# A change to a kernel

A Trainium2 kernel in Tile for eight cores. Each change is traced through the code before it is run; then its result is given, and at the end why.

## The inputs

From the reference program:

~~~python
kernel_name = 'mk_seq_postln_d1_jaxref_r8_88bb48'
~~~

The reference program's inputs, by name, type and shape, before any split over the cores:

~~~text
L0_attn_X: bfloat16 [8, 256, 256]
L0_attn_ln_g: bfloat16 [256]
L0_attn_ln_b: bfloat16 [256]
L0_attn_Wq: bfloat16 [256, 256]
L0_attn_bq: bfloat16 [256]
L0_attn_Wk: bfloat16 [256, 256]
L0_attn_bk: bfloat16 [256]
L0_attn_Wv: bfloat16 [256, 256]
L0_attn_bv: bfloat16 [256]
L0_attn_Wo: bfloat16 [256, 256]
L0_attn_bo: bfloat16 [256]
L0_ffn_gate_w: bfloat16 [64, 256]
L0_ffn_gate_up_proj: bfloat16 [64, 256, 192]
L0_ffn_down_proj: bfloat16 [64, 96, 256]
L0_ffn_shared_gate_w: bfloat16 [192, 256]
L0_ffn_shared_up_w: bfloat16 [192, 256]
L0_ffn_shared_down_w: bfloat16 [256, 192]
~~~

## The kernel

This version passes the check below.

~~~python
import numpy as np
import ml_dtypes
import concourse.bass as bass
from concourse import mybir
BF = mybir.dt.bfloat16
F32 = mybir.dt.float32
F16 = mybir.dt.float16
F32R = mybir.dt.float32r
ALU = mybir.AluOpType
ACTF = mybir.ActivationFunctionType
AX = mybir.AxisListType
CORES = ("core_a", "core_b", "hbm")
EPS = 1e-5
E, CAP, I = 64, 64, 96
EG = 8
def input_shard_spec():
    return {"L0_attn_X": (CORES, None, None), "L0_ffn_gate_up_proj": (CORES, None, None), "L0_ffn_down_proj": (CORES, None, None)}
def _consts():
    a = np.zeros((128, 520), np.float32)
    p = np.arange(128)[:, None]
    f = np.arange(128)[None, :]
    a[:, 0:128] = p == f
    a[:, 128:256] = 1.0
    a[:, 256:384] = np.where(f > p, -1e30, 0.0)
    a[:, 384:512] = np.where(f < p, -1e30, 0.0)
    q = np.arange(128)
    a[:, 512] = (q // 16) % 2 == 0
    a[:, 513] = (q // 16) % 2 == 1
    a[:, 514:516] = 0.25 * a[:, 512:514]
    a[:, 516] = q % 32 == 16
    a[:, 517] = q % 32 == 0
    c = np.zeros((128, 800), np.float32)
    c[:, 0:512] = np.tile(np.repeat(np.arange(64) + 1, 2), 4)[None, :]
    c[:, 512:640] = p < f
    c[:, 640:768] = (p % 8 == f % 8) & (p // 8 < f // 8)
    c[:, 768] = np.arange(128) // 2 + 1
    c[:, 769] = np.arange(128) % 2 == 0
    c[:, 770] = np.arange(128) % 2 == 1
    c[:8, 776:784] = np.arange(8)[:, None] < np.arange(8)[None, :]
    return a.astype(ml_dtypes.bfloat16), c.astype(ml_dtypes.bfloat16)
def kernel(tc, ins, outs):
    nc = tc.nc
    out = outs[0]
    sp, act, dve, pool, pe = nc.sync, nc.scalar, nc.vector, nc.gpsimd, nc.tensor
    ca, cc_ = _consts()
    cadram = nc.inline_tensor(ca, name="kca")
    ccdram = nc.inline_tensor(cc_, name="kcc")
    scr = nc.dram_tensor("pos_scr", [E, 256], BF)
    from contextlib import ExitStack
    with ExitStack() as st:
        sb = st.enter_context(tc.sbuf_pool(name="sb", bufs=1))
        pst = ExitStack()
        ps = pst.enter_context(tc.psum_pool(name="ps", bufs=1))
        st.enter_context(tc.manual_schedule())
        def T(shape, dt, name, **kw):
            return sb.tile(shape, dt, name=name, **kw)
        def PA(k, name):
            return ps.tile([128, 1024], F32, name=name, tag=f"A{k}")
        def PB(k, name):
            return ps.tile([128, 2, 512], F32, name=name, tag=f"B{k}")
        x = T([128, 2, 256], BF, "x")
        sp.dma_start(out=x[:], in_=ins["L0_attn_X"][0].rearrange("(i p) d -> p i d", p=128))
        ca_ = T([128, 520], BF, "ca")
        act.dma_start(out=ca_[:], in_=cadram[:, :])
        ident, ones, maskneg, maskT = (ca_[:, i * 128:(i + 1) * 128] for i in range(4))
        rows = T([1, 6, 256], BF, "rows")
        W = {n: T([128, 2, 256], F32R, n) for n in ("Wq", "Wk", "Wv", "Wo")}
        def ldrow(q, i, n):
            q.dma_start(out=rows[:, i, :], in_=ins["L0_attn_" + n][:].unsqueeze(0))
        def ldw(n):
            pool.dma_start(out=W[n][:], in_=ins["L0_attn_" + n][:, :].rearrange("(k p) d -> p k d", p=128))
        ldrow(sp, 0, "ln_g")
        ldrow(sp, 1, "ln_b")
        warm = T([128, 256], BF, "warm")
        dve.memset(warm[:], 1.0)
        eps_w = T([1, 1], F32, "eps_w")
        dve.memset(eps_w[:], 0.0)
        act.activation(out=eps_w[:], in_=eps_w[:], func=ACTF.Exp)
        ldrow(sp, 4, "bq")
        ldrow(sp, 5, "bk")
        ldrow(sp, 2, "bv")
        ldrow(sp, 3, "bo")
        gw = T([64, 256], BF, "gw")
        sp.dma_start(out=gw[:], in_=ins["L0_ffn_gate_w"][:, :])
        cst = T([128, 800], BF, "cst")
        sp.dma_start(out=cst[:], in_=ccdram[:, :])
        iota, U, Lmat = cst[:, 0:512], cst[:, 512:640], cst[:, 640:768]
        sg = T([96, 2, 256], BF, "sg")
        sp.dma_start(out=sg[:], in_=ins["L0_ffn_shared_gate_w"][:, :].rearrange("(k p) d -> p k d", p=96))
        su = T([96, 2, 256], BF, "su")
        sp.dma_start(out=su[:], in_=ins["L0_ffn_shared_up_w"][:, :].rearrange("(k p) d -> p k d", p=96))
        sd = T([128, 2, 192], BF, "sd")
        sp.dma_start(out=sd[:], in_=ins["L0_ffn_shared_down_w"][:, :].rearrange("(k p) d -> p k d", p=128))
        wgu = T([128, 2 * EG * 192 + 32], BF, "wgu")
        for k in range(2):
            sp.dma_start(out=wgu[:, k * EG * 192:(k + 1) * EG * 192].rearrange("p (e f) -> p e f", e=EG),
                         in_=ins["L0_ffn_gate_up_proj"][:, k * 128:(k + 1) * 128, :].rearrange("e p f -> p e f"))
        wdn = T([96, EG, 256], BF, "wdn")
        sp.dma_start(out=wdn[:], in_=ins["L0_ffn_down_proj"][:, :, :].rearrange("e p f -> p e f"))
        xall = T([128, 8, 2, 256], BF, "xall")
        call = T([8, 64], BF, "call")
        mwall = T([128, 8, 16], BF, "mwall")
        eall = [T([128, 8, 2, 256], BF, f"eall{b}") for b in range(2)]
        fin = [T([128, 8, 256], BF, f"fin{i}") for i in range(2)]
        mhalf = T([128, 2], F32, "mhalf")
        pool.memset(mhalf[:], -0.5)
        pw = T([1, 1], F32, "pw")
        pool.memset(pw[:], 1.0)
        ldw("Wq")
        ldw("Wk")
        ldw("Wv")
        cc = st.enter_context(tc.collective(replica_groups=[list(range(8))], shared_outs=[xall[:], call[:], mwall[:], eall[0][:], eall[1][:], fin[0][:], fin[1][:]], sems=7))
        sem_x, sem_c, sem_m, sem_e0, sem_e1, *sem_f = cc.sems
        def warmup(tile, n):
            for _ in range(n):
                pe.matmul(tile, lhsT=warm[:, 0:128], rhs=warm[:], start=True, stop=True)
        def rstd(mv, rs):
            dve.tensor_scalar(out=mv[:, 1::2], in0=mv[:, 1::2], scalar1=EPS, scalar2=None, op0=ALU.add)
            pool.tensor_tensor(out=rs, in0=mv[:, 1::2], in1=mhalf[:, 0:rs.shape[-1]], op=ALU.pow)
        zt = []
        for k in range(2):
            zt.append(PA(k, f"zt{k}"))
        wu = PB(0, "wu")
        warmup(wu[:, 0, 0:256], 16)
        mv1 = T([128, 2, 2], F32, "mv1")
        rs1 = T([128, 2], F32, "rs1")
        z = [T([128, 256], F32R, f"z{i}") for i in range(2)]
        s6 = T([128, 2, 6], F32, "s6")
        for i in range(2):
            dve.bn_stats(out=s6[:, i], in_=x[:, i, :])
            dve.bn_aggr(out=mv1[:, i], in_=s6[:, i])
        rstd(mv1[:].rearrange("p i t -> p (i t)"), rs1[:])
        idf = T([128, 128], F32R, "idf")
        act.copy(out=idf[:], in_=ident)
        pcb = PB(1, "pc")
        pc = pcb[:, 0, :]
        cols = T([128, 12], F32, "cols")
        kcol = T([128, 6], F32, "kcol")
        dve.tensor_copy(out=kcol[:], in_=ca_[:, 512:518])
        def rowcols(c, i):
            for k in range(2):
                pe.matmul(pc[:, c + k:c + k + 1], lhsT=rows[:, i, k * 128:(k + 1) * 128], rhs=ones[0:1, 0:1], start=True, stop=True)
        for c, i in ((0, 0), (2, 1), (4, 4), (6, 5)):
            rowcols(c, i)
        warmup(wu[:, 0, 0:256], 8)
        dve.tensor_copy(out=cols[:, 0:4], in_=pc[:, 0:4])
        biq = T([128, 2], F32, "biq")
        bik = T([128, 2, 2], F32, "bik")
        dve.tensor_scalar(out=biq[:], in0=pc[:, 4:6], scalar1=0.25, scalar2=None, op0=ALU.mult)
        for r in range(2):
            dve.tensor_scalar(out=bik[:, r], in0=pc[:, 6:8], scalar1=kcol[:, r:r + 1], scalar2=None, op0=ALU.mult)
        dve.tensor_scalar(out=z[0][:], in0=x[:, 0, :], scalar1=mv1[:, 0, 0:1], scalar2=rs1[:, 0:1], op0=ALU.subtract, op1=ALU.mult)
        dve.tensor_scalar(out=z[1][:], in0=x[:, 1, :], scalar1=mv1[:, 1, 0:1], scalar2=rs1[:, 1:2], op0=ALU.subtract, op1=ALU.mult)
        xT = T([128, 2, 256], F32R, "xT")
        for i in range(2):
            for k in range(2):
                pe.transpose(zt[k][:, i * 128:(i + 1) * 128].bitcast(F32R), z[i][:, k * 128:(k + 1) * 128], idf[:])
        act.activation(out=xT[:, 0, :], in_=zt[0][:, 0:256], func=ACTF.Identity, scale=cols[:, 0:1], bias=cols[:, 2:3])
        dve.tensor_scalar(out=xT[:, 1, :], in0=zt[1][:, 0:256], scalar1=cols[:, 1:2], scalar2=cols[:, 3:4], op0=ALU.mult, op1=ALU.add)
        ldw("Wo")
        nmp = [T([128, 2, 128], BF, f"nmp{u}") for u in range(8)]
        for u in range(8):
            pool.memset(nmp[u][:], 0.0)
        QT = T([128, 2, 256], F32R, "QT")
        KT = [T([128, 256], F32R, f"KT{g}") for g in range(4)]
        P = [T([128, 4, 384], F16, f"P{g}") for g in range(4)]
        ntS = [T([128, 2, 128], BF, f"ntS{u}") for u in range(8)]
        va = T([128, 2, 16, 17], F16, "va")
        pool.memset(va[:, :, :, 16:17], 1.0)
        rot = {"A": 0, "B": 0}
        def nxt(l, name):
            t = (PA if l == "A" else PB)(rot[l] % 2, name)
            rot[l] += 1
            return t
        def proj(G):
            pq = nxt("B", "pq")
            for b, n_ in enumerate(("Wq", "Wk")):
                for k in range(2):
                    pe.matmul(pq[:, b, 0:256], lhsT=W[n_][:, k, 128 * G:128 * G + 128], rhs=xT[:, k, :], start=(k == 0), stop=(k == 1))
            act.activation(out=QT[:, G, :], in_=pq[:, 0, 0:256], func=ACTF.Identity, scale=0.25, bias=biq[:, G:G + 1])
            for r in range(2):
                if G == 0:
                    dve.tensor_scalar(out=KT[2 * G + r][:], in0=pq[:, 1, 0:256], scalar1=kcol[:, r:r + 1], scalar2=bik[:, r, G:G + 1], op0=ALU.mult, op1=ALU.add)
                else:
                    act.activation(out=KT[2 * G + r][:], in_=pq[:, 1, 0:256], func=ACTF.Identity, scale=kcol[:, r:r + 1], bias=bik[:, r, G:G + 1])
        def diag(s):
            return s.rearrange("p (a b) -> p a b", b=128)[:, 0::2, :]
        def masks(s, m, stop, fill=0):
            for n in range(fill or 2):
                jj = n % 2
                pe.matmul(diag(s[:, jj * 512:jj * 512 + 384]), lhsT=ident, rhs=m.unsqueeze(1).to_broadcast([128, 2, 128]), start=fill > 0, stop=stop)
        def rows_of(u, jj):
            return slice(64 * (u % 2) + 32 * jj, 64 * (u % 2) + 32 * jj + 32)
        def p1mm(s, u, c):
            g = u // 2
            for jj in range(2):
                r = rows_of(u, jj)
                cs = slice(jj * 512 + 128 * c, jj * 512 + 128 + 256 * c)
                pe.matmul(s[:, cs], lhsT=QT[r, g // 2, c * 128:(c + 1) * 128], rhs=KT[g][r, 0:128 + 128 * c], start=(c == 0), stop=False)
        def p2mm(s, u, c):
            g = u // 2
            for jj in range(2):
                r = rows_of(u, jj)
                cs = slice(jj * 512 + 256 * c, jj * 512 + 256 + 128 * c)
                pe.matmul(s[:, cs], lhsT=KT[g][r, c * 128:(c + 1) * 128], rhs=QT[r, g // 2, 128 * c:256], start=(c == 0), stop=False)
        def heads2(s, lo, hi_):
            return s[:, 0:768].rearrange("p (a b) -> p a b", b=128)[:, lo // 128::4, :] if hi_ - lo == 128 else s[:, 128:896].rearrange("p (a b) -> p a b", b=256)[:, 0::2, :]
        def rowmax(s, u):
            nv = nmp[u][:].rearrange("p i (j c) -> p i j c", j=4)
            j = 2 * (u % 2)
            for i, (lo, hi_) in enumerate(((0, 128), (128, 384))):
                dve.tensor_reduce(out=nv[:, i, j:j + 2, 0:1], in_=heads2(s, lo, hi_), axis=AX.X, op=ALU.max, negate=True)
        sa, sb_ = {}, {}
        def passes(first, second, fill=0):
            for u in second:
                sb_[u] = PB(u % 2, "s2").rearrange("p a b -> p (a b)")
            for u in first:
                sa[u] = nxt("A", "s1")
                if fill:
                    masks(sa[u], maskneg, True, fill)
            for c in range(2):
                for u in first:
                    p1mm(sa[u], u, c)
                for u in second:
                    p2mm(sb_[u], u, c)
            for u in second:
                submax(u)
            for u in first:
                masks(sa[u], maskneg, True)
            for u in second:
                masks(sb_[u], maskT, True)
            for u in first:
                rowmax(sa[u], u)
        def addmax(u, spare):
            nt = spare[:, 896:1024].bitcast(BF).rearrange("p (i q) -> p i q", i=2)
            for i in range(2):
                pe.transpose(nt[:, i, :], nmp[u][:, i, :], ident)
            r = slice(64 * (u % 2), 64 * (u % 2) + 64)
            act.copy(out=ntS[u][r], in_=nt[r])
        def submax(u):
            ss = sb_[u]
            for c in range(2):
                for jj in range(2):
                    r = rows_of(u, jj)
                    cs = slice(jj * 512 + 256 * c, jj * 512 + 256 + 128 * c)
                    pe.matmul(ss[:, cs], lhsT=ca_[r, 517:518].to_broadcast([32, 128]),
                              rhs=ntS[u][r].rearrange("p i q -> p (i q)")[:, 128 * c:256], start=False, stop=False)
        def expo(u):
            j = 2 * (u % 2)
            act.activation(out=P[u // 2][:, j:j + 2, :], in_=sb_[u].rearrange("p (a b) -> p a b", a=2)[:, :, 0:384], func=ACTF.Exp)
        def vproj():
            pv = nxt("B", "pv")
            for i in range(2):
                pvi = pv[:, i, 0:256]
                for k in range(2):
                    pe.matmul(pvi, lhsT=xT[:, k, i * 128:(i + 1) * 128], rhs=W["Wv"][:, k, :], start=(k == 0), stop=False)
                pe.matmul(pvi, lhsT=ones[0:1, :], rhs=rows[:, 2, :], start=False, stop=True)
            return pv, pv[:, :, 0:256].rearrange("p i (h d) -> p i h d", d=16)
        def attv(pa, g, i):
            for j in range(4):
                h = 8 * (g // 2) + 2 * j + g % 2
                src = ((0, 0),) if i == 0 else ((1, 0), (2, 1))
                o_ = pa[:, i * 512 + h * 17:i * 512 + h * 17 + 17]
                for n, (c, kt) in enumerate(src):
                    pe.matmul(o_, lhsT=P[g][:, j, c * 128:(c + 1) * 128], rhs=va[:, kt, h, :], start=(n == 0), stop=(n == len(src) - 1))
        proj(0)
        proj(1)
        passes([0], [], 6)
        passes([1], [])
        pv, pvv = vproj()
        addmax(0, pv.rearrange("p a b -> p (a b)"))
        act.copy(out=va[:, :, :, 0:16], in_=pvv)
        for h in range(2, 8):
            passes([h], [h - 3] if h > 2 else [], 6 if h == 2 else 2 if h == 3 else 0)
            addmax(h - 1, sb_[h - 3] if h > 2 else PB(1, "nt").rearrange("p a b -> p (a b)"))
            if h > 2:
                expo(h - 3)
        pat = nxt("A", "pa")
        def attn_v(g):
            for i in range(2):
                attv(pat, g, i)
        passes([], [5, 6])
        addmax(7, sb_[5])
        expo(5)
        expo(6)
        attn_v(0)
        attn_v(1)
        passes([], [7])
        expo(7)
        attn_v(2)
        attn_v(3)
        av = [T([128, 16, 16], F32R, f"av{i}") for i in range(2)]
        rc = T([128, 2, 16], F32, "rc")
        for i in range(2):
            pa = pat[:, i * 512:i * 512 + 272].rearrange("p (h c) -> p h c", c=17)
            dve.reciprocal(out=rc[:, i].unsqueeze(2), in_=pa[:, :, 16:17])
            dve.tensor_tensor(out=av[i][:], in0=pa[:, :, 0:16], in1=rc[:, i].unsqueeze(2).to_broadcast([128, 16, 16]), op=ALU.mult)
        pst.close()
        ps = st.enter_context(tc.psum_pool(name="ps2", bufs=1, reuse_waits="tile"))
        def P1(tag, name):
            return ps.tile([128, 512], F32, name=name, tag=f"t{tag}")
        tiles = [P1(k, f"first{k}") for k in range(8)]
        aT = [T([128, 2, 128], F32R, f"aT{i}") for i in range(2)]
        ys = T([128, 2, 256], F32R, "ys")
        yT = [T([128, 2, 128], F32R, f"yT{i}") for i in range(2)]
        x1 = T([128, 2, 256], F32R, "x1")
        hi = T([128, 2, 256], BF, "hi")
        mv2 = T([128, 2, 2], F32, "mv2")
        nmu = T([128, 2], F32, "nmu")
        rs2 = T([128, 2], F32, "rs2")
        s62 = T([128, 2, 6], F32, "s62")
        gT = T([128, 2, 64], F32R, "gT")
        sgT = T([128, 2, 192], BF, "sgT")
        suT = T([128, 2, 192], BF, "suT")
        sdT = T([96, 2, 256], BF, "sdT")
        sgb = T([128, 64], F32, "sgb")
        po, at, yt, lg = tiles[2:4], tiles[4:6], tiles[0:2], tiles[4:6]
        for i in range(2):
            pe.matmul(po[i][:, 0:256], lhsT=ones[0:1, :], rhs=rows[:, 3, :], start=True, stop=False)
            pe.matmul(po[i][:, 0:256], lhsT=ident, rhs=x[:, i, :], start=False, stop=False)
        wtb, wt2 = tiles[6][:].bitcast(BF), tiles[7][:].bitcast(BF)
        for k in range(2):
            pe.transpose(wt2[:, k * 64:(k + 1) * 64], gw[:, k * 128:(k + 1) * 128], ident[0:64, 0:64])
        for i in range(2):
            for k in range(2):
                pe.transpose(at[i][:, k * 128:(k + 1) * 128].bitcast(F32R), av[i][:].rearrange("p h d -> p (h d)")[:, k * 128:(k + 1) * 128], idf[:])
        for src, off in ((sg, 0), (su, 384)):
            for k in range(2):
                for m in range(2):
                    c = off + k * 192 + m * 96
                    pe.transpose(wtb[:, c:c + 96], src[:, m, k * 128:(k + 1) * 128], ident[0:96, 0:96])
        act.copy(out=aT[0][:].rearrange("p k t -> p (k t)"), in_=at[0][:, 0:256])
        dve.tensor_copy(out=aT[1][:].rearrange("p k t -> p (k t)"), in_=at[1][:, 0:256])
        dve.tensor_copy(out=gT[:].rearrange("p k e -> p (k e)"), in_=wt2[:, 0:128])
        for i in range(2):
            for k in range(2):
                pe.matmul(po[i][:, 0:256], lhsT=aT[i][:, k, :], rhs=W["Wo"][:, k, :], start=False, stop=(k == 1))
        onr = T([128, 128], F32R, "onr")
        pool.tensor_copy(out=onr[:], in_=ones)
        act.copy(out=ys[:, 0, :], in_=po[0][:, 0:256])
        dve.tensor_copy(out=ys[:, 1, :], in_=po[1][:, 0:256])
        for i in range(2):
            for k in range(2):
                pe.transpose(yt[i][:, k * 128:(k + 1) * 128].bitcast(F32R), ys[:, i, k * 128:(k + 1) * 128], idf[:])
        sgw = P1(7, "sgw")[:, 0:64]
        for k in range(2):
            pe.matmul(sgw, lhsT=onr[:], rhs=gT[:, k, :], start=(k == 0), stop=(k == 1))
        for i in range(2):
            dve.bn_stats(out=s62[:, i], in_=ys[:, i, :].bitcast(F32))
            dve.bn_aggr(out=mv2[:, i], in_=s62[:, i])
            if i == 0:
                dve.tensor_copy(out=yT[1][:].rearrange("p k t -> p (k t)"), in_=yt[1][:, 0:256])
                act.copy(out=yT[0][:].rearrange("p k t -> p (k t)"), in_=yt[0][:, 0:256])
        act.copy(out=sgb[:], in_=sgw)
        dve.tensor_scalar(out=nmu[:], in0=mv2[:, :, 0], scalar1=-1.0, scalar2=None, op0=ALU.mult)
        rstd(mv2[:].rearrange("p i t -> p (i t)"), rs2[:])
        lg = [P1(4 + i, f"lg{i}") for i in range(2)]
        for i in range(2):
            for k in range(2):
                pe.matmul(lg[i][:, 0:64], lhsT=yT[i][:, k, :], rhs=gT[:, k, :], start=(k == 0), stop=(k == 1))
        act.copy(out=sgT[:].rearrange("p k m -> p (k m)"), in_=wtb[:, 0:384])
        act.copy(out=suT[:].rearrange("p k m -> p (k m)"), in_=wtb[:, 384:768])
        wtc = P1(0, "wtc")[:].bitcast(BF)
        for m in range(2):
            for k in range(2):
                c = m * 256 + k * 128
                pe.transpose(wtc[0:96, c:c + 128], sd[:, k, m * 96:(m + 1) * 96], ident)
        mx = T([128, 2, 8], F32, "mx")
        lgc = T([128, 2, 64], F32, "lgc")
        nmx = T([128, 2], F32, "nmx")
        msk = T([128, 2, 64], BF, "msk")
        ex = T([128, 2, 64], F32, "ex")
        sm = T([128, 2], F32, "sm")
        wn = T([128, 2, 64], BF, "wn")
        mwx = T([128, 8, 2, 8], BF, "mwx")
        cn = P1(1, "cn")
        for i in range(2):
            dve.scalar_tensor_tensor(out=lgc[:, i, :], in0=sgb[:], scalar=nmu[:, i:i + 1], in1=lg[i][:, 0:64], op0=ALU.mult, op1=ALU.add)
            dve.max(out=mx[:, i, :], in_=lgc[:, i, :])
            dve.tensor_scalar(out=nmx[:, i:i + 1], in0=mx[:, i, 0:1], scalar1=rs2[:, i:i + 1], scalar2=-1.0, op0=ALU.mult, op1=ALU.mult)
            dve.tensor_scalar(out=msk[:, i, :], in0=lgc[:, i, :], scalar1=mx[:, i, 5:6], scalar2=None, op0=ALU.is_ge)
            act.activation(out=ex[:, i, :], in_=lgc[:, i, :], func=ACTF.Exp, bias=nmx[:, i:i + 1], scale=rs2[:, i:i + 1], accum_out=sm[:, i:i + 1])
            pe.matmul(cn[0:1, 0:64], lhsT=ones[:, 0:1], rhs=msk[:, i, :], start=(i == 0), stop=(i == 1))
        for i in range(2):
            dve.tensor_scalar(out=hi[:, i, :], in0=ys[:, i, :], scalar1=mv2[:, i, 0:1], scalar2=rs2[:, i:i + 1], op0=ALU.subtract, op1=ALU.mult)
        inc_x = cc.remote_dma_broadcast_einops(xall[:].rearrange("p r i d -> p r (i d)"), hi[:].rearrange("p i d -> p (i d)"), remote_sem=sem_x, repeat="R p f -> S p R f")
        for i in range(2):
            dve.reciprocal(out=sm[:, i:i + 1], in_=sm[:, i:i + 1])
            dve.tensor_scalar(out=wn[:, i, :], in0=ex[:, i, :], scalar1=sm[:, i:i + 1], scalar2=1e-30, op0=ALU.mult, op1=ALU.max)
            dve.tensor_tensor(out=mwx[:, :, i, :], in0=wn[:, i, :].rearrange("p (c e) -> p c e", e=8), in1=msk[:, i, :].rearrange("p (c e) -> p c e", e=8), op=ALU.mult)
        act.copy(out=sdT[:].rearrange("p k m -> p (k m)"), in_=wtc[0:96, 0:512])
        inc_m = cc.remote_dma_broadcast_einops(mwall[:], mwx[:].rearrange("p c i e -> p c (i e)"), remote_sem=sem_m, rearrange="R p S f -> S p R f")
        slw = T([1, 1], F32, "slw")
        act.activation(out=slw[:], in_=pw[:], func=ACTF.Silu)
        cnt = T([1, 64], BF, "cnt")
        dve.tensor_copy(out=cnt[:], in_=cn[0:1, 0:64])
        inc_c = cc.remote_dma_broadcast_einops(call[:], cnt[:], remote_sem=sem_c, repeat="R p c -> S (R p) c")
        ppt = P1(7, "pp")
        pp = ppt[:, 0:128].rearrange("p (i e) -> p i e", i=2)
        pe.matmul(pp[:, 0, :], lhsT=U, rhs=msk[:, 0, :], start=True, stop=True)
        pe.matmul(pp[:, 1, :], lhsT=U, rhs=msk[:, 1, :], start=True, stop=False)
        pe.matmul(pp[:, 1, :], lhsT=ones, rhs=msk[:, 0, :], start=False, stop=True)
        posp = T([128, 2, 64], BF, "posp")
        dve.scalar_tensor_tensor(out=posp[:], in0=pp, scalar=1.0, in1=msk[:], op0=ALU.add, op1=ALU.mult)
        pid = dve.partition_id()
        triB = T([8, 128], BF, "triB")
        dve.tensor_copy(out=triB[:], in_=cst[0:8, bass.ds(pid + 776, 1)].to_broadcast([8, 128]))
        parity = T([128, 2], F32, "parity")
        dve.tensor_copy(out=parity[:], in_=cst[:, 769:771])
        slotid = T([128, 1], F32, "slotid")
        dve.tensor_copy(out=slotid[:], in_=cst[:, 768:769])
        hz = T([96, 8, 64, 2], BF, "hz")
        pool.memset(hz[:], 0.0)
        dve.memset(wgu[:, 2 * EG * 192:], 0.0)
        hTp = P1(0, "hTp")[:].bitcast(BF)
        hT = T([128, 2, 256], BF, "hT")
        for k in range(2):
            for i in range(2):
                pe.transpose(hTp[:, k * 256 + i * 128:k * 256 + (i + 1) * 128], hi[:, i, k * 128:(k + 1) * 128], ident)
        act.copy(out=hT[:].rearrange("p k t -> p (k t)"), in_=hTp[:, 0:512])
        gu = [P1(2 + a, f"gu{a}") for a in range(2)]
        for dst, wT in ((gu[0][0:96], sgT), (gu[1][0:96], suT)):
            for m in range(2):
                for k in range(2):
                    pe.matmul(dst[:, m * 256:(m + 1) * 256], lhsT=wT[:, k, m * 96:(m + 1) * 96], rhs=hT[:, k, :], start=(k == 0), stop=(k == 1))
        shid = T([96, 512], BF, "shid")
        shg = T([96, 512], BF, "shg")
        act.activation(out=shg[:], in_=gu[0][0:96, :], func=ACTF.Silu)
        cc.wait_inc(sem_m, inc_m, acquire=[mwall[:]])
        mf = mwall[:].rearrange("p r (i e) -> p (r i) e", e=8)
        ma = T([128, 128], BF, "ma")
        dve.tensor_scalar(out=ma[:], in0=mwall[:].rearrange("p r f -> p (r f)"), scalar1=0.0, scalar2=None, op0=ALU.is_gt)
        tct = P1(6, "tct")
        pe.matmul(tct[:, 0:1], lhsT=ma[:], rhs=ones[:, 0:1], start=True, stop=True)
        tcs = T([128, 1], BF, "tcs")
        dve.tensor_copy(out=tcs[:], in_=tct[:, 0:1])
        palt = P1(7, "palt")
        pal = palt[:, 0:128]
        pe.matmul(pal, lhsT=U, rhs=ma[:], start=True, stop=False)
        pe.matmul(pal, lhsT=tcs[:].to_broadcast([128, 128]), rhs=Lmat, start=False, stop=True)
        pall = T([128, 16, 8], BF, "pall")
        dve.scalar_tensor_tensor(out=pall[:].rearrange("p t e -> p (t e)"), in0=pal, scalar=1.0, in1=ma[:], op0=ALU.add, op1=ALU.mult)
        cc.wait_inc(sem_c, inc_c, acquire=[call[:]])
        bpt = P1(6, "bpt")
        bp = bpt[:, 0:64]
        pe.matmul(bp, lhsT=triB[:], rhs=call[:], start=True, stop=True)
        D = []
        posk = T([128, 2, 64], BF, "posk")
        for t in range(16):
            d = T([128, 4, 64, 2], BF, f"D{t}")
            dve.tensor_tensor(out=d[:], in0=pall[:, t].rearrange("p (j h) -> p j h", h=2).unsqueeze(2).to_broadcast([128, 4, 64, 2]),
                              in1=iota.rearrange("p (j s h) -> p j s h", j=4, h=2), op=ALU.is_equal)
            D.append(d)
            if t == 1:
                gpos = T([128, 2, 64], F32, "gpos")
                dve.tensor_tensor(out=gpos[:], in0=bp.unsqueeze(1).to_broadcast([128, 2, 64]), in1=posp[:], op=ALU.add)
                dve.tensor_tensor(out=posk[:], in0=gpos[:], in1=msk[:], op=ALU.mult)
        dve.tensor_tensor(out=shid[:], in0=shg[:], in1=gu[1][0:96, :], op=ALU.mult)
        for i in range(2):
            dve.tensor_scalar(out=x1[:, i, :], in0=ys[:, i, :], scalar1=mv2[:, i, 0:1], scalar2=rs2[:, i:i + 1], op0=ALU.subtract, op1=ALU.mult)
        cc.wait_inc(sem_x, inc_x, acquire=[xall[:]])
        gx = [P1(4 + k, f"gx{k}") for k in range(2)]
        for t in range(16):
            for k in range(2):
                pe.matmul(gx[k][:], lhsT=xall[:, t // 2, t % 2, k * 128:(k + 1) * 128],
                          rhs=D[t][:].rearrange("p j s h -> p (j s h)"), start=(t == 0), stop=(t == 15))
            if t == 2:
                ptp = P1(6, "ptp")[0:64, 0:128].bitcast(BF)
                for i in range(2):
                    pe.transpose(ptp[:, i * 128:(i + 1) * 128], posk[:, i, :], ident)
                pts = T([64, 256], BF, "pts")
                act.copy(out=pts[:], in_=ptp)
                sp.dma_start(out=scr[:, :], in_=pts[:])
        DT = []
        for c in range(8):
            pb = T([128, 4, 256], BF, f"pb{c}")
            src = scr[c * 8:(c + 1) * 8, :].rearrange("(j h) t -> h j t", h=2)
            for h in range(2):
                sp.dma_start(out=pb[h::2], in_=src[h].unsqueeze(0).to_broadcast([64, 4, 256]))
            DT.append(pb)
        def dtile(c):
            dt_ = T([128, 4, 256], BF, f"DT{c}")
            dve.tensor_scalar(out=dt_[:], in0=DT[c][:], scalar1=slotid[:], scalar2=None, op0=ALU.is_equal)
            DT[c] = dt_
        gxs = T([128, 2, 4, 2, 64], BF, "gxs")
        gxv = [gx[k][:].rearrange("p (j s h) -> p j h s", j=4, h=2) for k in range(2)]
        act.copy(out=gxs[:, 0], in_=gxv[0])
        dve.tensor_copy(out=gxs[:, 1], in_=gxv[1])
        gps, ups = (P1(2 + a, f"gu2{a}")[:].rearrange("p (e s) -> p e s", e=8) for a in range(2))
        def gateup(b):
            for off, dst in ((0, gps), (96, ups)):
                for e in range(4 * b, 4 * b + 4):
                    for k in range(2):
                        c = (k * EG + e) * 192 + off
                        pe.matmul(dst[:, e, :], lhsT=wgu[:, c:c + 128], rhs=gxs[:, k, e // 2, e % 2, :], start=(k == 0), stop=(k == 1))
        sgm = T([96, 8, 64], BF, "sgm")
        eos = [T([128, 2, 256], BF, f"eos{b}") for b in range(2)]
        sem_e, inc_e = (sem_e0, sem_e1), [None, None]
        bwp = P1(6, "bwp")
        bw = bwp[:, 0:8].rearrange("p (j h) -> p j h", h=2)
        bws = T([128, 4], F32, "bws")
        bwt = T([128, 4, 2], F32, "bwt")
        gateup(0)
        gateup(1)
        def slotw(j):
            for t in range(16):
                pe.matmul(bw[:, j, :], lhsT=D[t][:, j].rearrange("p s h -> p (s h)"), rhs=mf[:, t, 2 * j:2 * j + 2], start=(t == 0), stop=(t == 15))
        for b in range(2):
            act.activation(out=sgm[:, 4 * b:4 * b + 4, :], in_=gps[0:96, 4 * b:4 * b + 4, :], func=ACTF.Silu)
        for b in range(2):
            for h in range(2):
                dve.tensor_tensor(out=hz[:, 4 * b + h:4 * b + 4:2, :, h], in0=sgm[:, 4 * b + h:4 * b + 4:2, :], in1=ups[0:96, 4 * b + h:4 * b + 4:2, :], op=ALU.mult)
            slotw(2 * b)
            slotw(2 * b + 1)
            dve.tensor_tensor(out=bwt[:, 2 * b:2 * b + 2], in0=bw[:, 2 * b:2 * b + 2], in1=parity[:].unsqueeze(1).to_broadcast([128, 2, 2]), op=ALU.mult)
            dve.tensor_reduce(out=bws[:, 2 * b:2 * b + 2].unsqueeze(2), in_=bwt[:, 2 * b:2 * b + 2], axis=AX.X, op=ALU.add)
            for jj in range(2):
                eo = P1(4 + jj if b == 0 else 7 - jj, "eo")
                for h in range(2):
                    e = 4 * b + 2 * jj + h
                    pe.matmul(eo[:, 0:256], lhsT=hz[:, e].rearrange("p s h -> p (s h)"), rhs=wdn[:, e, :], start=(h == 0), stop=(h == 1))
                q = 2 * b + jj
                if jj == 0:
                    act.activation(out=eos[b][:, jj, :], in_=eo[:, 0:256], func=ACTF.Copy, scale=bws[:, q:q + 1])
                else:
                    dve.tensor_scalar(out=eos[b][:, jj, :], in0=eo[:, 0:256], scalar1=bws[:, q:q + 1], scalar2=None, op0=ALU.mult)
            inc_e[b] = cc.remote_dma_broadcast_einops(eall[b][:].rearrange("p r j d -> p r (j d)"), eos[b][:].rearrange("p j d -> p (j d)"), remote_sem=sem_e[b], repeat="R p f -> S p R f")
        acc = [P1(i, f"acc{i}")[:, 0:256] for i in range(2)]
        for c in range(8):
            dtile(c)
        for i in range(2):
            pe.matmul(acc[i], lhsT=idf[:], rhs=x1[:, i, :], start=True, stop=False)
            for m in range(2):
                pe.matmul(acc[i], lhsT=shid[:, m * 256 + i * 128:m * 256 + (i + 1) * 128], rhs=sdT[:, m, :], start=False, stop=False)
        for b in range(2):
            cc.wait_inc(sem_e[b], inc_e[b], acquire=[eall[b][:]])
            for i in range(2):
                for c in range(8):
                    for jj in range(2):
                        pe.matmul(acc[i], lhsT=DT[c][:, 2 * b + jj, i * 128:(i + 1) * 128], rhs=eall[b][:, c, jj, :], start=False, stop=(b == 1 and c == 7 and jj == 1))
        o = [T([128, 256], BF, f"o{i}") for i in range(2)]
        mv3 = T([128, 2, 2], F32, "mv3")
        rs3 = T([128, 2], F32, "rs3")
        s63 = T([128, 2, 6], F32, "s63")
        inc_f = [None, None]
        for i in range(2):
            dve.bn_stats(out=s63[:, i], in_=acc[i])
            dve.bn_aggr(out=mv3[:, i], in_=s63[:, i])
            rstd(mv3[:, i], rs3[:, i:i + 1])
            dve.tensor_scalar(out=o[i][:], in0=acc[i], scalar1=mv3[:, i, 0:1], scalar2=rs3[:, i:i + 1], op0=ALU.subtract, op1=ALU.mult)
            inc_f[i] = cc.remote_dma_broadcast_einops(fin[i][:], o[i][:], remote_sem=sem_f[i], repeat="R p f -> S p R f")
        for i in range(2):
            cc.wait_inc(sem_f[i], inc_f[i], acquire=[fin[i][:]])
            (sp, act)[i].dma_start(out=out[:, i * 128:(i + 1) * 128, :].rearrange("r p d -> p r d"), in_=fin[i][:])
~~~

## The check

Each version is built for the chip and then run in the instruction-level simulator with its race detector on. The run must end, and the outputs must be finite and agree with the reference within bounds. A version can fail by a data race, a semaphore race, a deadlock, NaN or inf, wrong values, a read of memory that it has not written, or a refusal by the build. The simulator fills memory that was never written with NaN and refuses most reads of bytes that still belong to an earlier tile. Tile gives a tile its slot at its first write; tiles of one tag take their slots in the order in which the code first writes them, while other ready work may be reordered; a deadlock over slots is found when the kernel is built.

## Change 1, to the kernel above

~~~diff
--- before.py
+++ after.py
@@ -69,6 +69,8 @@
             q.dma_start(out=rows[:, i, :], in_=ins["L0_attn_" + n][:].unsqueeze(0))
         def ldw(n):
             pool.dma_start(out=W[n][:], in_=ins["L0_attn_" + n][:, :].rearrange("(k p) d -> p k d", p=128))
+        ldrow(act, 4, "bq")
+        ldrow(act, 5, "bk")
         ldrow(sp, 0, "ln_g")
         ldrow(sp, 1, "ln_b")
         warm = T([128, 256], BF, "warm")
@@ -76,8 +78,6 @@
         eps_w = T([1, 1], F32, "eps_w")
         dve.memset(eps_w[:], 0.0)
         act.activation(out=eps_w[:], in_=eps_w[:], func=ACTF.Exp)
-        ldrow(sp, 4, "bq")
-        ldrow(sp, 5, "bk")
         ldrow(sp, 2, "bv")
         ldrow(sp, 3, "bo")
         gw = T([64, 256], BF, "gw")
@@ -115,7 +115,7 @@
             for _ in range(n):
                 pe.matmul(tile, lhsT=warm[:, 0:128], rhs=warm[:], start=True, stop=True)
         def rstd(mv, rs):
-            dve.tensor_scalar(out=mv[:, 1::2], in0=mv[:, 1::2], scalar1=EPS, scalar2=None, op0=ALU.add)
+            pool.tensor_scalar(out=mv[:, 1::2], in0=mv[:, 1::2], scalar1=EPS, scalar2=None, op0=ALU.add)
             pool.tensor_tensor(out=rs, in0=mv[:, 1::2], in1=mhalf[:, 0:rs.shape[-1]], op=ALU.pow)
         zt = []
         for k in range(2):
@@ -143,18 +143,19 @@
         for c, i in ((0, 0), (2, 1), (4, 4), (6, 5)):
             rowcols(c, i)
         warmup(wu[:, 0, 0:256], 8)
+        dve.tensor_scalar(out=z[0][:], in0=x[:, 0, :], scalar1=mv1[:, 0, 0:1], scalar2=rs1[:, 0:1], op0=ALU.subtract, op1=ALU.mult)
+        dve.tensor_scalar(out=z[1][:], in0=x[:, 1, :], scalar1=mv1[:, 1, 0:1], scalar2=rs1[:, 1:2], op0=ALU.subtract, op1=ALU.mult)
         dve.tensor_copy(out=cols[:, 0:4], in_=pc[:, 0:4])
         biq = T([128, 2], F32, "biq")
         bik = T([128, 2, 2], F32, "bik")
         dve.tensor_scalar(out=biq[:], in0=pc[:, 4:6], scalar1=0.25, scalar2=None, op0=ALU.mult)
         for r in range(2):
             dve.tensor_scalar(out=bik[:, r], in0=pc[:, 6:8], scalar1=kcol[:, r:r + 1], scalar2=None, op0=ALU.mult)
-        dve.tensor_scalar(out=z[0][:], in0=x[:, 0, :], scalar1=mv1[:, 0, 0:1], scalar2=rs1[:, 0:1], op0=ALU.subtract, op1=ALU.mult)
-        dve.tensor_scalar(out=z[1][:], in0=x[:, 1, :], scalar1=mv1[:, 1, 0:1], scalar2=rs1[:, 1:2], op0=ALU.subtract, op1=ALU.mult)
         xT = T([128, 2, 256], F32R, "xT")
         for i in range(2):
             for k in range(2):
                 pe.transpose(zt[k][:, i * 128:(i + 1) * 128].bitcast(F32R), z[i][:, k * 128:(k + 1) * 128], idf[:])
+        warmup(wu[:, 0, 0:256], 4)
         act.activation(out=xT[:, 0, :], in_=zt[0][:, 0:256], func=ACTF.Identity, scale=cols[:, 0:1], bias=cols[:, 2:3])
         dve.tensor_scalar(out=xT[:, 1, :], in0=zt[1][:, 0:256], scalar1=cols[:, 1:2], scalar2=cols[:, 3:4], op0=ALU.mult, op1=ALU.add)
         ldw("Wo")
@@ -167,22 +168,20 @@
         ntS = [T([128, 2, 128], BF, f"ntS{u}") for u in range(8)]
         va = T([128, 2, 16, 17], F16, "va")
         pool.memset(va[:, :, :, 16:17], 1.0)
-        rot = {"A": 0, "B": 0}
-        def nxt(l, name):
-            t = (PA if l == "A" else PB)(rot[l] % 2, name)
-            rot[l] += 1
-            return t
+        nA = iter(range(100))
+        def nxtA(name):
+            return PA(next(nA) % 2, name)
         def proj(G):
-            pq = nxt("B", "pq")
-            for b, n_ in enumerate(("Wq", "Wk")):
+            pq, pk = PB(0, "pq"), PB(1, "pk")
+            for t, n_ in ((pq, "Wq"), (pk, "Wk")):
                 for k in range(2):
-                    pe.matmul(pq[:, b, 0:256], lhsT=W[n_][:, k, 128 * G:128 * G + 128], rhs=xT[:, k, :], start=(k == 0), stop=(k == 1))
+                    pe.matmul(t[:, 0, 0:256], lhsT=W[n_][:, k, 128 * G:128 * G + 128], rhs=xT[:, k, :], start=(k == 0), stop=(k == 1))
             act.activation(out=QT[:, G, :], in_=pq[:, 0, 0:256], func=ACTF.Identity, scale=0.25, bias=biq[:, G:G + 1])
             for r in range(2):
                 if G == 0:
-                    dve.tensor_scalar(out=KT[2 * G + r][:], in0=pq[:, 1, 0:256], scalar1=kcol[:, r:r + 1], scalar2=bik[:, r, G:G + 1], op0=ALU.mult, op1=ALU.add)
+                    dve.tensor_scalar(out=KT[2 * G + r][:], in0=pk[:, 0, 0:256], scalar1=kcol[:, r:r + 1], scalar2=bik[:, r, G:G + 1], op0=ALU.mult, op1=ALU.add)
                 else:
-                    act.activation(out=KT[2 * G + r][:], in_=pq[:, 1, 0:256], func=ACTF.Identity, scale=kcol[:, r:r + 1], bias=bik[:, r, G:G + 1])
+                    act.activation(out=KT[2 * G + r][:], in_=pk[:, 0, 0:256], func=ACTF.Identity, scale=kcol[:, r:r + 1], bias=bik[:, r, G:G + 1])
         def diag(s):
             return s.rearrange("p (a b) -> p a b", b=128)[:, 0::2, :]
         def masks(s, m, stop, fill=0):
@@ -213,9 +212,9 @@
         sa, sb_ = {}, {}
         def passes(first, second, fill=0):
             for u in second:
-                sb_[u] = PB(u % 2, "s2").rearrange("p a b -> p (a b)")
+                sb_[u] = nxtA("s2") if u == 6 else PB(1 - u // 7 if u > 4 else u % 2, "s2").rearrange("p a b -> p (a b)")
             for u in first:
-                sa[u] = nxt("A", "s1")
+                sa[u] = nxtA("s1")
                 if fill:
                     masks(sa[u], maskneg, True, fill)
             for c in range(2):
@@ -249,7 +248,7 @@
             j = 2 * (u % 2)
             act.activation(out=P[u // 2][:, j:j + 2, :], in_=sb_[u].rearrange("p (a b) -> p a b", a=2)[:, :, 0:384], func=ACTF.Exp)
         def vproj():
-            pv = nxt("B", "pv")
+            pv = PB(0, "pv")
             for i in range(2):
                 pvi = pv[:, i, 0:256]
                 for k in range(2):
@@ -264,9 +263,9 @@
                 for n, (c, kt) in enumerate(src):
                     pe.matmul(o_, lhsT=P[g][:, j, c * 128:(c + 1) * 128], rhs=va[:, kt, h, :], start=(n == 0), stop=(n == len(src) - 1))
         proj(0)
-        proj(1)
         passes([0], [], 6)
         passes([1], [])
+        proj(1)
         pv, pvv = vproj()
         addmax(0, pv.rearrange("p a b -> p (a b)"))
         act.copy(out=va[:, :, :, 0:16], in_=pvv)
@@ -275,7 +274,6 @@
             addmax(h - 1, sb_[h - 3] if h > 2 else PB(1, "nt").rearrange("p a b -> p (a b)"))
             if h > 2:
                 expo(h - 3)
-        pat = nxt("A", "pa")
         def attn_v(g):
             for i in range(2):
                 attv(pat, g, i)
@@ -283,6 +281,7 @@
         addmax(7, sb_[5])
         expo(5)
         expo(6)
+        pat = nxtA("pa")
         attn_v(0)
         attn_v(1)
         passes([], [7])
~~~

### Trace

**1. The hunks, in order.**
- Loads: `ldrow` of `bq` and `bk` moves from queue `sp` to queue `act`, before `ln_g`. It touches `rows[:, 4, :]` and `rows[:, 5, :]`.
- `rstd`: the EPS add moves from `dve` to `pool`, in place on `mv[:, 1::2]`. There are three users: mv1, mv2 and mv3.
- The `z[0]` and `z[1]` writes move ahead of the `cols`, `biq` and `bik` reads of `pc`.
- Four more warm-up matmuls into `wu` (B0) follow the `zt` transposes.
- `nxt`/`rot` is replaced by `nxtA`. `proj` uses B0 for Q and B1 for K, each in its bank 0.
- `passes`: s2 of u=6 goes to an A tile, u=5 to B1, u=7 to B0.
- `vproj` names B0. `proj(1)` moves after `passes([1], [])`. `pat` is taken later, from `nxtA`.

**2. Row loads.** `rows`, `W`, `ldrow` and `ca_` are all defined above the new lines. The two DMAs write rows 4 and 5; the four on `sp` write rows 0, 1, 2 and 3, so the bytes are disjoint. They are plain BF to BF copies, which the SP and ACT queues both accept. The reader is `rowcols(4, 4)` and `rowcols(6, 5)`, traced after the loads, so a completion wait is generated for each. Nothing on `act` ahead of these DMAs waits on a consumer of `bq`. Closed.

**3. EPS add on Pool.** Is the operand legal there? mv1, mv2 and mv3 are SBUF `T(...)` tiles in F32. GPSIMD must not touch PSUM, and the PSUM input `acc[i]` is read by `dve.bn_stats` only. Shapes: mv1 rearranged is [128,4], so `1::2` gives [128,2]; `mv3[:, i]` is [128,2], so it gives [128,1], matching `rs3[:, i:i + 1]` and `mhalf[:, 0:1]`. The add with an immediate is simple arithmetic.

The next Pool instruction, the `pow`, reads what the add wrote. The Trainium skill's GPSIMD page warns that consecutive Pool instructions are no barrier between Q7 cores when one reads partitions that a different core wrote. Here each partition reads its own value, so core k reads what core k wrote, and the two accesses are a tracked read-after-write on one tile besides.

Cross-engine: `bn_aggr` on DVE writes mv and the Pool add follows with a dependency. DVE then reads column 0 (the mean) while Pool writes column 1. The bytes differ, and the `z`, `hi`, `x1` and `o` writes need `rs` anyway. `nmu` reads `mv2[:, :, 0]`, again disjoint. Pool order: the three `ldw` calls precede the add, as they preceded the pow, and none waits on DVE results. The value is the same fp32 variance plus EPS.

**4. The z move.** DVE order is now: `kcol` copy, z0, z1, cols, biq, bik, xT[1]. z0 needs `rs1`, from Pool, whose inputs come from earlier DVE work. Does anything z needs wait for `cols`? Its inputs are x, mv1 and rs1 only. PE transposes z with `idf`, copied by ACT earlier. ACT's xT[0] reads `cols`, written by DVE before xT[1]. The traced code writes `cols` before that read. No loop of waits.

**5. Extra warm-up.** `wu` still holds B0, because the next B0 tile is `pq`, first written in `proj(0)` below. The matmuls write bank 0 of B0 with start=True; `zt` lives in A0 and A1, so no has_written bit of a live group is cleared. `warm` was memset. `wu` has no reader, so its release depends on PE alone.

**6. proj(0).** The Q group is `pq[:, 0, 0:256]` in B0 and the K group is `pk[:, 0, 0:256]` in B1. The consumers follow: QT reads `pq`, KT reads `pk[:, 0, ...]` in both the DVE and the ACT branch. B1 previously held `pc`; its readers are cols, biq and bik on DVE, which precede xT[1]. PE must wait for xT[1] for its k=1 matmul anyway, so slot waiting adds no cycle. ACT and DVE read different banks.

**7. proj(1) after passes 0 and 1.** Which QT and KT do u=0 and u=1 read? g=u//2=0, so KT[0] and QT[:, 0]. Then u=2 and u=3 read g=1, so KT[1] and QT[:, 0], all from `proj(0)`. First need of QT[:, 1] and KT[2] is u=4, traced at h=4, after `proj(1)`. Its tiles: B0 after the first `pq` (QT on ACT), B1 after the first `pk` (KT[0], KT[1] on DVE, ahead of the rowmax calls). Then `pv` takes B0 after ACT's QT[:, 1], and `nt` takes B1 after ACT's KT[2] and KT[3]. ACT runs those before the ntS[0] copy. Every wait points backward.

**8. B and A rotation.** B sequence: pv B0, nt B1, s2 of u=0 B0, 1 B1, 2 B0, 3 B1, 4 B0, then 5: `1 - 5 // 7` = 1, B1; 7: `1 - 1` = 0, B0. The B1 owner before u=5 is u=3, finished by `expo(3)` at h=6. The B0 owner before u=7 is u=4, finished by `expo(4)` at h=7, with addmax(6) also done in it.

A counter: s1 of u=0..7 takes counts 0..7. Count 8 is s2 of u=6, A0; count 9 is `pat`, A1. A0's previous owner is s1 of u=6, last read by `rowmax(6)`; A1's is s1 of u=7, last read by `rowmax(7)`. Both DVE reads are traced before, and depend only on earlier work.

**9. Is the u=6 tile the wrong kind?** Python's conditional binds the `.rearrange` to the PB branch only, so `sb_[6]` is the raw PA tile. PA is [128, 1024] already flat. `p2mm`, `submax` and `masks` index it flat, by column slices, as `p1mm` and `masks` do for s1. `expo` calls `sb_[u].rearrange` on the tile itself; `PB(...).rearrange` and `pv.rearrange` show a tile offers that. jj=1 uses columns 512 to 895, the second bank, so each group stays in one bank.

**10. Concurrent groups.** In `passes([], [5, 6])` u=5 writes B1 from rows 64 to 127 and u=6 writes A0 from rows 0 to 63. Every (u, jj) pair has its own bank, so no two row tiles share one. submax(5) and submax(6) need ntS[5] and ntS[6], made at h=6 and h=7. `addmax(7, sb_[5])` transposes into columns 896 to 1023 of B1 after the mask with stop=True. It clears bits in that bank but nothing accumulates there afterwards, and `expo(5)` reads data at 512:896 untouched.

**11. pat.** `attn_v` reads `pat` when called, and the assignment precedes `attn_v(0)`. u=7's s2 in B0 is clear of pat in A1 and of s2 of u=6 in A0. attn_v(3) follows `expo(7)`. No use of `nxt` or `rot` remains.

**12. Hand-over to ps2.** If the banks follow first use, A1 is banks 2 and 3, now under `tiles[2:4]`, which are `po`. Could `po` be written while DVE still reads pat? `reuse_waits="tile"` makes the new tile wait for the old tile's accesses, the DVE reciprocals and multiplies. Those wait only for earlier attention matmuls, so PE stalls but no cycle forms. tiles 0 and 1 wait for `expo(6)`, 4 and 5 for `expo(7)`, 6 and 7 for `expo(5)` and the ntS[7] copy, all issued earlier.

**13. Weighing.** No fault was met. Values are unchanged apart from the engine doing one fp32 add. The riskiest new access is `po` over the banks of `pat`, closed by the pool's `reuse_waits="tile"`; next is s2 of u=6 in A0, closed by `rowmax(6)` preceding it. The forecast is a pass.

Verdict before the run: it passes the check (chance of passing: 91 in 100).

### Result

The version passed the check.

## Why change 1 passed

A near version was refused by the build:

~~~text
AssertionError: tensor_scalar on nc.gpsimd: op0=add and op1=pow must each be one of bypass, add, subtract, mult, max, min, is_equal, is_gt, is_ge, is_le, is_lt, the Pool engine's TENSOR_SCALAR op set (neuron-cc: NCC_IXCG966 "Instruction engine check failed (Pool)"; a bit-vector op pair is a Vector-engine-only form there, NCC_IBIR766). not_equal and the bit-vector ops run on nc.vector.tensor_scalar; divide, pow, mod and abs_max on neither engine's tensor_scalar
~~~

From that version to this one:

~~~diff
--- before.py
+++ after.py
@@ -116,5 +116,6 @@
                 pe.matmul(tile, lhsT=warm[:, 0:128], rhs=warm[:], start=True, stop=True)
         def rstd(mv, rs):
-            pool.tensor_scalar(out=rs, in0=mv[:, 1::2], scalar1=EPS, scalar2=-0.5, op0=ALU.add, op1=ALU.pow)
+            pool.tensor_scalar(out=mv[:, 1::2], in0=mv[:, 1::2], scalar1=EPS, scalar2=None, op0=ALU.add)
+            pool.tensor_tensor(out=rs, in0=mv[:, 1::2], in1=mhalf[:, 0:rs.shape[-1]], op=ALU.pow)
         zt = []
         for k in range(2):
~~~

The easiest place to break was the move of the EPS add in `rstd` to Pool. The line that keeps it right is `pool.tensor_scalar(out=mv[:, 1::2], in0=mv[:, 1::2], scalar1=EPS, scalar2=None, op0=ALU.add)`: its only operation is `add`, which is in the Pool TENSOR_SCALAR set that the message prints. The power stays in the following `pool.tensor_tensor(..., op=ALU.pow)`, a form the passing kernel already used.

The near version fused both into one instruction, `scalar2=-0.5, op0=ALU.add, op1=ALU.pow`. The build refused it, and the message names `op0=add and op1=pow` and says `pow` works on neither engine's `tensor_scalar`. So the deciding rule comes from the message. Splitting the instruction is all that differs between the two.

The other risks close in the code. All operands of `rstd` are SBUF tiles, as Pool requires. `proj(1)` still precedes u=4, the first use of `QT[:, 1]` and `KT[2]`. Counts 8 and 9 of `nxtA` put s2 of u=6 in A0 and `pat` in A1, whose earlier tiles end with `rowmax(6)` and `rowmax(7)`.

On a chip. No chip run of this version is shown, and a pass in the simulator leaves that open.

The trace in hindsight. Step 3 decided it, though it closed the legality of the Pool operation with "simple arithmetic" and never held `add` against an operation set; the message supplies that set. Its remark that `acc[i]` "is read by `dve.bn_stats` only" is false: the `dve.tensor_scalar` that writes `o[i]` reads it too. That reader is also on DVE, so Pool still touches no PSUM.

Step 12 rests on a premise that is not shown: "If the banks follow first use, A1 is banks 2 and 3". First writes go `wu` (B0), `pc` (B1), `zt[0]` (A0), `zt[1]` (A1), so if the banks follow first writes, A1 is banks 6 and 7. In that case `po` would not lie over it: banks 2 and 3 would be B1, and since `po` is also the first written in `ps2`, the same premise would put it in banks 0 and 1, over B0. Its per-tile waits rest on the placement, and so does the riskiest access in step 13, "`po` over the banks of `pat`". The real placement is not printed, and the effect given to `reuse_waits="tile"` was a guess.

The pass settles the slot-cycle and race doubts for the checker.

To carry over. When arithmetic moves to a Pool `tensor_scalar`, check both `op0` and `op1` against the set the builder accepts there; `pow` is refused in `tensor_scalar`, though here the separate Pool `tensor_tensor` with `pow` builds.
